# A change to a kernel

A Trainium2 kernel in raw Bass. Each change is traced through the code before it is run; then its result is given, and at the end why.

## The inputs

From the reference program:

~~~python
kernel_name = 'mk_recurrent_d2_jaxref_r8_94a98e'
~~~

The reference program's inputs, by name, type and shape:

~~~text
L0_attn_x: float32 [8, 512, 128]
L0_attn_Wq: float32 [128, 128]
L0_attn_Wk: float32 [128, 128]
L0_attn_Wv: float32 [128, 128]
L0_attn_Wo: float32 [128, 128]
L0_ffn_gate_w: float32 [8, 128]
L0_ffn_expert_w: float32 [8, 128, 128]
L1_attn_Wq: float32 [128, 128]
L1_attn_bq: float32 [128]
L1_attn_Wk: float32 [128, 128]
L1_attn_bk: float32 [128]
L1_attn_Wv: float32 [128, 128]
L1_attn_bv: float32 [128]
L1_attn_Wo: float32 [128, 128]
L1_attn_bo: float32 [128]
L1_attn_slopes: float32 [16]
L1_ffn_Wg: float32 [128, 8]
L1_ffn_W1: float32 [8, 128, 256]
L1_ffn_W2: float32 [8, 256, 128]
~~~

## The kernel

This version passes the check below. Parts that the changes do not touch are left out, as marked.

~~~python
from contextlib import ExitStack, contextmanager
import concourse.bass as bass
from concourse import mybir
F32 = mybir.dt.float32
BF16 = mybir.dt.bfloat16
ALU = mybir.AluOpType
ACT = mybir.ActivationFunctionType
AX = mybir.AxisListType
P = 128
BATCH, SEQ, D = 8, 512, 128
HEADS, DK = 16, 8
PAIRS, GROUPS = HEADS // 2, HEADS // 4
NBLK = SEQ // P
E = 8
F = 256
NF = F // P
LAYERS = (0, 1)
EPS = 1e-5
INV_SQRT_DK = 1.0 / float(DK) ** 0.5
MASKED = -1e30
TERMS = [(0, 0), (0, 1), (0, 2), (1, 0), (1, 1), (2, 0)]
BIAS_ROW = 2 * DK * len(TERMS)
MAX_ROW = P - 3
VW = 32
SCORE_UNITS = (1.0, 1.6)
PERIOD = PAIRS * sum(SCORE_UNITS)
SCORES_AT = (0.0, PERIOD + PAIRS * SCORE_UNITS[0])
PROBS_AT = (4.7, PERIOD + 12.7)
FIRST = 1.5
def evenly(t0, t1, steps):
    return [(t0 + (t1 - t0) * n / len(steps), s) for n, s in enumerate(steps)]
def expert_steps(l):
    out = [("bc", l, 0)]
    for e in range(E):
        if l == 0:
            out += ([("bc", 0, e + 1)] if e + 1 < E else []) + [("y0", 0, e)]
        else:
            out += [("h", 1, e, f) for f in range(NF)] + ([("bc", 1, e + 1)] if e + 1 < E else [])
            out += [("y1", 1, e, f) for f in range(NF)]
    return out
GATE_LINKS = (3, 5, 6, 5, 4)
def timeline():
    at = []
    for l in LAYERS:
        unit, t0, t1 = SCORE_UNITS[l], SCORES_AT[l], PROBS_AT[l]
        for p in range(PAIRS):
            at += evenly(t0 + p * unit, t0 + (p + 1) * unit, [("s", l, p, j, qb) for j in range(2) for qb in range(NBLK)])
        for g in range(GROUPS):
            at += [(t0 + 2 * (g + 1) * unit + 0.05, ("neg", l, g)), (t0 + 2 * (g + 1) * unit + 0.55, ("mT", l, g))]
            t, quarter = t1 + 2 * g * unit, unit / 2
            for kb in range(NBLK):
                at += evenly(t + kb * quarter, t + (kb + 1) * quarter, [("st", l, g, m, kb) for m in range(4)])
                at += [(t + (kb + 1) * quarter + 0.25, ("pv", l, g, kb))]
    front = [(1.55, ("load", 0)), (2.6, ("ln", 0)), (3.0, ("xn", 0)), (3.4, ("xnT", 0)),
             (3.8, ("proj", 0, "q")), (3.95, ("proj", 0, "qr")), (4.25, ("proj", 0, "k")), (4.4, ("proj", 0, "kr")),
             (4.7, ("gate", 0)), (5.5, ("ohT", 0)), (7.6, ("hi", 0, "q")), (8.0, ("hi", 0, "k")),
             (8.4, ("mid", 0, "q")), (8.8, ("mid", 0, "k")), (12.8, ("v", 0)), (16.2, ("keep", 0)),
             (21.6, ("silu", 0)), (22.0, ("gmul", 0))]
    front += evenly(12.9, 14.9, [("ext", 0, n) for n in range(len(TERMS))])
    front += evenly(12.95, 21.3, expert_steps(0))
    at += [(t - PERIOD, s) for t, s in front]
    at += evenly(14.3, 15.1, [("rcp", 0, c) for c in range(NBLK)])
    at += [(15.2, ("nrm", 0)), (15.8, ("wo", 0)), (16.0, ("xT", 0)), (16.3, ("ln", 1)), (16.7, ("xn", 1)),
           (17.1, ("xnT", 1)), (17.3, ("proj", 1, "q")), (17.35, ("gate", 1)), (17.5, ("proj", 1, "k")),
           (17.6, ("gexp", 1)), (17.7, ("hi", 1, "q")), (17.9, ("hi", 1, "k")), (18.4, ("mid", 1, "q")),
           (18.7, ("mid", 1, "k"))]
    at += evenly(18.0, 20.5, [("gate2", 1, n) for n in range(len(GATE_LINKS))])
    rear = [(1.6, ("ohT", 1)), (5.5, ("v", 1)), (9.0, ("hold", 1)), (12.0, ("silu", 1)), (12.2, ("gmul", 1))]
    rear += evenly(5.2, 7.2, [("ext", 1, n) for n in range(len(TERMS))])
    rear += evenly(1.8, 11.8, expert_steps(1))
    at += [(t + PERIOD, s) for t, s in rear]
    at += [(t + 2 * PERIOD, s) for t, s in evenly(6.5, 7.5, [("rcp", 1, c) for c in range(NBLK)])
           + [(7.6, ("nrm", 1)), (8.1, ("wo", 1)), (8.3, ("xT", 1))]]
    end = lambda t: FIRST + PERIOD * (1 + (t - FIRST) // PERIOD)
    for n, (t, s) in enumerate(at):
        if s[0] == "pv" and s[3] == NBLK - 1:
            last_exp = PROBS_AT[s[1]] + 2 * SCORE_UNITS[s[1]] * (s[2] + 1) - 1e-3
            at[n] = (min(t, end(last_exp) - 1e-4), s)
    return at
TIMELINE = timeline()
LAG = {s: int((t - FIRST) // PERIOD) for t, s in TIMELINE}
lag = LAG.__getitem__
IN_ORDER = [s for _, s in sorted(((t - FIRST) % PERIOD, s) for t, s in TIMELINE)]
def has(first, end, lag):
    return 0 <= first - lag and end - 1 - lag < BATCH
def schedule(first, end):
    return [s for s in IN_ORDER if has(first, end, lag(s))]
W_KINDS = ("xnT", "proj", "gate", "v", "ohT", "bc", "h", "mT", "wo", "xT")
class Segment:
    def __init__(self, first, end, before):
        self.first, self.end = first, end
        self.steps = schedule(first, end)
        self.uses, self.offset = {}, dict(before)
        for ring, kinds in (("work", W_KINDS), ("score", ("s",)), ("scoreT", ("st",))):
            self.uses[ring] = {s: n for n, s in enumerate(s for s in self.steps if s[0] in kinds)}
            before[ring] += len(self.uses[ring]) * (end - first)
        assert end - first == 1 or all(len(u) % 2 == 0 for u in self.uses.values())
def segments():
    before = {"work": 0, "score": 0, "scoreT": 0}
    lags = set(LAG.values())
    edges = list(range(min(lags), max(lags) + 1)) + list(range(BATCH + min(lags), BATCH + max(lags) + 1))
    return [Segment(first, end, before) for first, end in zip(edges, edges[1:])]
class Turn:
    def __init__(self, eng, seg, i, rises, rings):
        self.eng, self.seg, self.i, self.bases, self.waits = eng, seg, i, {}, 0
        self.looped = seg.end - seg.first > 1
        if self.looped:
            self.scratch = [eng.alloc_register(f"wait_value{n}") for n in range(8)]
            for per in sorted(set(rises) | {len(uses) // 2 for ring, uses in seg.uses.items() if ring in rings}):
                self.bases[per] = eng.alloc_register(f"iteration_times_{per}")
                eng.reg_mul(self.bases[per], i, per)
    def has(self, lag):
        return has(self.seg.first, self.seg.end, lag)
    def value(self, per, const):
        if not self.looped:
            assert self.i * per + const > 0
            return self.i * per + const
        assert self.seg.first * per + const > 0
        if const == 0:
            return self.bases[per]
        reg = self.scratch[self.waits % len(self.scratch)]
        self.waits += 1
        self.eng.reg_add(reg, self.bases[per], const)
        return reg
@contextmanager
def iterations(eng, seg, rises, rings=("work", "score", "scoreT")):
    if seg.end - seg.first > 1:
        with eng.Fori(seg.first, seg.end) as i:
            yield Turn(eng, seg, i, rises, rings)
    else:
        yield Turn(eng, seg, seg.first, (), ())
class Signal:
    def __init__(self, ctx, nc, name, per=1, credit=0):
        self.sem = ctx.enter_context(nc.semaphore(name))
        self.per, self.credit = per, credit
    def __call__(self, turn, lag, k=1):
        return self.sem, turn.value(self.per, self.credit + k - lag * self.per)
class Ring:
    def __init__(self, ctx, nc, name):
        self.name = name
        self.banks = [ctx.enter_context(nc.psum_tensor(f"{name}{i}", [P, SEQ], F32)) for i in range(2)]
        self.full = [ctx.enter_context(nc.semaphore(f"{name}_full{i}")) for i in range(2)]
        self.free = [ctx.enter_context(nc.semaphore(f"{name}_free{i}")) for i in range(2)]
    def place(self, turn, step):
        return turn.seg.offset[self.name] + turn.seg.uses[self.name][step]
    def count(self, turn, step, extra):
        per = len(turn.seg.uses[self.name]) // 2 if turn.looped else 0
        return turn.value(per, self.place(turn, step) // 2 + 1 + extra - per * turn.seg.first)
    def bank(self, turn, step):
        return self.banks[self.place(turn, step) % 2]
    def filled(self, turn, step):
        return self.full[self.place(turn, step) % 2], self.count(turn, step, 0)
    def freed(self, turn, step):
        return self.free[self.place(turn, step) % 2], self.count(turn, step, 0)
    def emptied(self, turn, step):
        return self.free[self.place(turn, step) % 2], self.count(turn, step, 1)
    def full_sem(self, turn, step):
        return self.full[self.place(turn, step) % 2]
    def free_sem(self, turn, step):
        return self.free[self.place(turn, step) % 2]
def two_layer_kernel(nc, x, wq0, wq0r, wk0, wk0r, wv0, wo0, gate0, expert0, wq1, wk1, wv1, wo1, gate1, w1, w2,
                     bq1, bk1, bv1, bo1, slopes, cos_t, sin_t, ident, causal, rank, select, key_rows, out):
    ctx = ExitStack()
    with ctx:
        def sb(name, shape, dt=F32):
            return ctx.enter_context(nc.sbuf_tensor(name, shape, dt))
        def sig(name, per=1, credit=0):
            return Signal(ctx, nc, name, per, credit)
        proj_w = {(0, "q"): sb("wq0_s", [P, D]), (0, "qr"): sb("wq0r_s", [P, D]), (0, "k"): sb("wk0_s", [P, D]),
                  (0, "kr"): sb("wk0r_s", [P, D]), (1, "q"): sb("wq1_s", [P, D]), (1, "k"): sb("wk1_s", [P, D])}
        wv_s = [sb("wv0_s", [P, D]), sb("wv1_s", [P, D])]
        wo_s = [sb("wo0_s", [P, D]), sb("wo1_s", [P, D])]
        gate_s = [sb("gate0_s", [P, E]), sb("gate1_s", [P, E])]
        expert_s = sb("expert_s", [P, E, D])
        w1_s = sb("w1_s", [P, E, F])
        w2_s = sb("w2_s", [P, E, NF, D])
        bq_s, bk_s, bo_s = sb("bq_s", [P, 1]), sb("bk_s", [P, 1]), sb("bo_s", [P, 1])
        bv_s = sb("bv_s", [P, D])
# ... lines 179 to 190 left out
        ln_rstd = [sb(f"ln_rstd{l}", [P, NBLK]) for l in LAYERS]
        xn = sb("xn", [P, NBLK, D])
        xnT = [sb(f"xnT{l}", [P, SEQ]) for l in LAYERS]
        rope_a = {n: sb(f"rope_a_{n}", [P, SEQ]) for n in "qk"}
        rope_b = {n: sb(f"rope_b_{n}", [P, SEQ]) for n in "qk"}
        full = {n: sb(f"full_{n}", [P, SEQ]) for n in "qk"}
        rest = rope_a
        parts = {n: sb(f"parts_{n}", [P, 3, SEQ], BF16) for n in "qk"}
        k_ext = [sb(f"k_ext{l}", [P, PAIRS, SEQ], BF16) for l in LAYERS]
        q_ext = [[sb(f"q_ext{l}_{j}", [P, PAIRS, SEQ], BF16) for j in range(2)] for l in LAYERS]
# ... lines 201 to 204 left out
        NEG_ROWS = 3 * 2 * NBLK
# ... lines 206 to 212 left out
        causal_s = stage[:, 4352:4352 + P]
        o_quad = sb("o_quad", [P, GROUPS, SEQ])
        o_heads = [sb(f"o_heads{l}", [P, SEQ]) for l in LAYERS]
        o_den = [sb(f"o_den{l}", [P, SEQ]) for l in LAYERS]
# ... lines 217 to 222 left out
        comb3_b = sb("comb3_b", [P, NBLK, 3, E], BF16)
        ohT = [sb("ohT0", [E, SEQ], BF16), sb("ohT1", [3 * E, SEQ], BF16)]
        x_e = [sb(f"x_e{i}", [P, SEQ]) for i in range(2)]
        hid = [sb(f"hid{i}", [P, SEQ]) for i in range(2)]
        y_s, y_sig = sb("y_s", [P, SEQ]), sb("y_sig", [P, SEQ])
        g_s = [sb(f"g_s{l}", [P, SEQ]) for l in LAYERS]
        W, S, T = Ring(ctx, nc, "work"), Ring(ctx, nc, "score"), Ring(ctx, nc, "scoreT")
        o_ps = ctx.enter_context(nc.psum_tensor("o_ps", [P, SEQ], F32))
        y_ps = ctx.enter_context(nc.psum_tensor("y_ps", [P, SEQ], F32))
        def per_layer(name, per=1):
            return [sig(f"{name}_{l}", per) for l in LAYERS]
        first_in, staged_in, rest_in, consts_cast, slope_step, zeroed, ones_set, static_rows = (
            ctx.enter_context(nc.semaphore(n)) for n in
# ... lines 236 to 241 left out
        EXT_DMAS = 3 * len(TERMS)
        ext_done = per_layer("ext_done", 16 * EXT_DMAS)
        GATE_OPS = (5, 2 + sum(GATE_LINKS))
        gate_step = [sig(f"gate_step_{l}", GATE_OPS[l]) for l in LAYERS]
        gate_exp = sig("gate_exp")
        y_full = per_layer("y_full")
        neg_step = per_layer("neg_step", 4 * GROUPS)
        mrow_in = [[sig(f"mrow_in{l}_{i}", 32 * GROUPS // 2) for i in range(2)] for l in LAYERS]
        mask_done = sig("mask_done", GROUPS * NBLK)
        pv_done = per_layer("pv_done", GROUPS)
        o_out = per_layer("o_out", GROUPS)
        o_moved = per_layer("o_moved", 16 * 8)
        rcp_done, nrm_done = per_layer("rcp_done", NBLK), per_layer("nrm_done")
# ... lines 255 to 257 left out
        LOADS = [[(ident_s[:], ident), (proj_w[0, "q"][:], wq0), (proj_w[0, "qr"][:], wq0r), (proj_w[0, "k"][:], wk0),
                  (proj_w[0, "kr"][:], wk0r), (gate_s[0][:], gate0), (cos_s[:], cos_t), (sin_s[:], sin_t),
                  (rank_s[:], rank), (wv_s[0][:], wv0)],
                 [(select_s, select), (causal_s, causal), (keyrow_s, key_rows), (slope_s[:, 0:1], slopes)],
# ... lines 262 to 264 left out
        N_FIRST, N_STAGED, N_REST = (16 * len(group) for group in LOADS)
        N_CASTS = 6
        N_ZERO = 6
        N_STATIC = 16 * (3 + 2 * 6)
        SEGMENTS = segments()
        def before_group(t, l, grp, g):
            if grp >= 2:
                return [(l, grp - 2, g)]
            other = (0, grp + 2, g - 1) if l == 1 else (1, grp + 2, g + 2)
            same = (l, grp + 2, g + 1)
            return [c for c in (other, same) if t.has(c[2])][:1]
        def before_layer(t, l, g):
            other = (0, g - 1) if l == 1 else (1, g + 2)
            return [c for c in (other, (l, g + 1)) if t.has(c[1])][:1]
        def keys_of(l, qb):
            return P * (qb + 1) if l == 0 else SEQ
        def first_query(l, kb):
            return P * kb if l == 0 else 0
        block = ctx.enter_context(nc.Block())
        @block.sync
        def _(sp):
# ... lines 286 to 290 left out
            sp.wait_ge(consts_cast, N_CASTS)
            over_pairs = lambda rows: keyrowb_s[rows].unsqueeze(1).to_broadcast([rows.stop - rows.start, PAIRS, SEQ])
            for l in LAYERS:
                sp.dma_start(k_ext[l][MAX_ROW:P], over_pairs(slice(6, 9))).then_inc(static_rows, 16)
# ... lines 295 to 299 left out
            for seg in SEGMENTS:
                with iterations(sp, seg, (1, 2, NBLK), ("work", "scoreT")) as t:
                    for step in seg.steps:
                        kind, l, g = step[0], step[1], lag(step)
                        if kind == "ext":
                            n = step[2]
                            waits = []
                            if n == 0:
                                waits.append(lo_done[l](t, g, 2))
                                if t.has(g + 1):
                                    waits.append(T.filled(t, ("st", l, GROUPS - 1, 3, NBLK - 1)))
                            for wait in waits:
                                sp.wait_ge(*wait)
                            qp, kp = TERMS[n]
                            row = 2 * DK * n
                            sp.dma_start(k_ext[l][row:row + 2 * DK], parts["k"][:, kp, :]).then_inc(ext_done[l].sem, 16)
                            for j in range(2):
                                sp.dma_start(q_ext[l][j][row + DK * j:row + DK * j + DK],
                                             parts["q"][64 * j:64 * j + 64, qp, :]).then_inc(ext_done[l].sem, 16)
                        elif kind == "mT":
                            grp = step[2]
                            sp.wait_ge(*W.emptied(t, step))
                            for j in range(2):
                                dst = q_ext[l][j][MAX_ROW:P, 2 * grp:2 * grp + 2, :].rearrange("r a (k n) -> r (a k) n", k=NBLK)
                                sp.dma_start(dst, neg_row[grp % 2][NEG_ROWS * j:NEG_ROWS * (j + 1), :])\
                                  .then_inc(mrow_in[l][grp % 2].sem, 16)
                        elif kind == "pv" and step[2:] == (GROUPS - 1, NBLK - 1):
                            sp.wait_ge(*o_out[l](t, g, GROUPS))
                            for m in range(4):
                                to = slice(32 * m, 32 * m + 32)
                                sp.dma_start(o_heads[l][to], o_quad[32 * m:32 * m + DK]).then_inc(o_moved[l].sem, 16)
                                sp.dma_start(o_den[l][to], o_quad[32 * m + DK:32 * m + 2 * DK]).then_inc(o_moved[l].sem, 16)
                        elif kind == "load" and seg.first >= 0:
                            if t.has(g + 1):
                                copied = kept(t, g + 1)
                                sp.wait_ge(zeroed, N_ZERO)
                                sp.wait_ge(*copied)
                            sp.dma_start(x_in[:], x[t.i - g]).then_inc(x_loaded.sem, 16)
                        elif kind == "xT" and l == 1:
                            sum_done = W.emptied(t, step)
                            sp.wait_ge(zeroed, N_ZERO)
# ... lines 341 to 344 left out
        def _(pe):
            pe.wait_ge(first_in, N_FIRST)
            def steps(t):
                for step in t.seg.steps:
                    kind, l, g = step[0], step[1], lag(step)
                    if kind in W_KINDS:
                        bank = W.bank(t, step)
                        bank_b = bank[:].bitcast(BF16)
                        full_sem = W.full_sem(t, step)
                    if t.seg.first == -1:
                        if step == ("ohT", 0):
                            pe.wait_ge(consts_cast, N_CASTS)
                        elif step == ("bc", 0, 0):
                            pe.wait_ge(rest_in, N_REST)
                        elif step == ("s", 0, 0, 0, 0):
                            pe.wait_ge(static_rows, N_STATIC)
                            pe.wait_ge(ones_set, 2)
                    if kind == "xnT":
                        pe.wait_ge(*xn_done[l](t, g))
                        pe.wait_ge(*W.freed(t, step))
                        for k in range(NBLK):
                            mm = pe.transpose(bank[:, P * k:P * k + P], xn[:, k, :], ident_s[:])
                        mm.then_inc(full_sem, 1)
                    elif kind == "proj":
                        pe.wait_ge(*W.emptied(t, ("xnT", l)))
                        pe.wait_ge(*W.freed(t, step))
                        pe.matmul(bank[:], proj_w[l, step[2]][:], xnT[l][:], start=True, stop=True).then_inc(full_sem, 1)
                    elif kind in ("gate", "v"):
                        rhs, n = (gate_s[l], E) if kind == "gate" else (wv_s[l], P)
                        if kind == "gate" or l == 0:
                            pe.wait_ge(*W.emptied(t, ("xnT", l)))
                        pe.wait_ge(*W.freed(t, step))
                        for k in range(NBLK):
                            mm = pe.matmul(bank[:, n * k:n * k + n], xnT[l][:, P * k:P * k + P], rhs[:], start=True, stop=True)
                        mm.then_inc(full_sem, 1)
                    elif kind == "ohT":
                        pe.wait_ge(*gate_step[l](t, g, GATE_OPS[l]))
                        pe.wait_ge(*W.freed(t, step))
                        rows = ohT[l].shape[0]
                        for k in range(NBLK):
                            src = onehot_b[:, k, :] if l == 0 else comb3_b[:, k, :, :].rearrange("p a e -> p (a e)")
                            mm = pe.transpose(bank_b[0:rows, P * k:P * k + P], src, identb_s[:])
                        mm.then_inc(full_sem, 1)
                    elif kind == "bc":
                        e = step[2]
                        pe.wait_ge(*W.emptied(t, ("ohT", l)))
                        pe.wait_ge(*W.freed(t, step))
                        pe.matmul(bank[:], selectb_s[0:ohT[l].shape[0], e, :], ohT[l][:], start=True, stop=True)\
                          .then_inc(full_sem, 1)
                    elif kind == "y0":
                        e = step[2]
                        pe.wait_ge(*W.emptied(t, ("bc", 0, e)))
                        if e == 0 and t.has(1):
                            pe.wait_ge(*g_done[1](t, 1))
# ... lines 399 to 401 left out
                    elif kind == "h":
                        e, f = step[2:]
                        pe.wait_ge(*W.emptied(t, ("bc", 1, e)))
                        pe.wait_ge(*W.freed(t, step))
                        pe.matmul(bank[:], w1_s[:, e, P * f:P * f + P], x_e[e % 2][:], start=True, stop=True).then_inc(full_sem, 1)
                    elif kind == "y1":
                        e, f = step[2:]
                        pe.wait_ge(*W.emptied(t, ("h", 1, e, f)))
                        if e == 0 and f == 0 and t.has(0):
                            pe.wait_ge(*y_read(t, 0))
                        mm = pe.matmul(y_ps[:], w2_s[:, e, f, :], hid[f][:], start=e == 0 and f == 0, stop=e == E - 1 and f == NF - 1)
                        if e == E - 1 and f == NF - 1:
                            mm.then_inc(y_full[1].sem, 1)
                    elif kind == "s":
# ... lines 416 to 424 left out
                        mm.then_inc(S.full_sem(t, step), 1)
                    elif kind == "mT":
                        grp = step[2]
                        split, freed = neg_step[l](t, g, 4 * grp + 4), W.freed(t, step)
# ... lines 429 to 433 left out
                    elif kind == "st":
                        grp, m, kb = step[2:]
                        p, j = 2 * grp + m // 2, m % 2
                        if m == 0 and kb == 0:
                            pe.wait_ge(*mrow_in[l][grp % 2](t, g, 32 * (grp // 2 + 1)))
                        pe.wait_ge(*T.freed(t, step))
                        n = first_query(l, kb)
                        pe.matmul(T.bank(t, step)[:, n:SEQ], k_ext[l][:, p, P * kb:P * kb + P], q_ext[l][j][:, p, n:SEQ],
                                  start=True, stop=True).then_inc(T.full_sem(t, step), 1)
                    elif kind == "pv":
                        grp, kb = step[2:]
                        if l == 0:
                            pe.wait_ge(*mask_done(t, g, NBLK * grp + kb + 1))
                        pe.wait_ge(*T.emptied(t, ("st", l, grp, 3, kb)))
                        if kb == 0 and grp > 0:
                            pe.wait_ge(*o_out[l](t, g, grp))
                        if kb == 0 and grp == 0:
                            for l2, g2 in before_layer(t, l, g):
                                pe.wait_ge(*o_out[l2](t, g2, GROUPS))
                        n = first_query(l, kb)
                        for m in range(4):
                            mm = pe.matmul(o_ps[32 * m:32 * m + VW, n:SEQ], v_ext[l][:, kb, 4 * grp + m, :],
                                           probs[:, kb, m, n:SEQ], start=kb == 0, stop=kb == NBLK - 1)
                        if kb == NBLK - 1:
                            mm.then_inc(pv_done[l].sem, 1)
                    elif kind == "wo":
                        pe.wait_ge(*nrm_done[l](t, g))
                        pe.wait_ge(*W.freed(t, step))
                        pe.matmul(bank[:], wo_s[l][:], o_heads[l][:], start=True, stop=True).then_inc(full_sem, 1)
                    elif kind == "xT":
                        pe.wait_ge(*W.emptied(t, ("wo", l)))
                        pe.wait_ge(*W.freed(t, step))
                        for k in range(NBLK):
                            mm = pe.transpose(bank[:, P * k:P * k + P], g_s[l][:, P * k:P * k + P], ident_s[:])
                        mm.then_inc(full_sem, 1)
            for seg in SEGMENTS:
                with iterations(pe, seg, (1, NBLK, GATE_OPS[0], GATE_OPS[1], 4 * GROUPS, 16 * GROUPS, 16 * EXT_DMAS)) as turn:
                    steps(turn)
        @block.scalar
        def _(act):
            act.wait_ge(ones_set, 2)
            def steps(t):
                for step in t.seg.steps:
                    kind, l, g = step[0], step[1], lag(step)
                    if t.seg.first == 0 and step == ("st", 0, 0, 0, 0):
                        act.wait_ge(static_rows, N_STATIC)
                        act.wait_ge(rest_in, N_REST)
                    if kind == "xnT":
                        act.wait_ge(*W.filled(t, step))
                        nc.scalar.copy(xnT[l][:], W.bank(t, step)[:]).then_inc(W.free_sem(t, step), 1)
                    elif kind == "proj" and l == 1:
                        bias = {"q": bq_s, "k": bk_s}[step[2]]
                        if step[2] == "q" and t.has(-1):
                            act.wait_ge(*rest_done[0](t, -1, 2))
                        act.wait_ge(*W.filled(t, step))
                        nc.scalar.activation(full[step[2]][:], W.bank(t, step)[:], ACT.Identity, bias=bias[:, 0:1])\
                          .then_inc(W.free_sem(t, step), 1)
                    elif kind == "hi":
                        i = "qk".index(step[2])
                        if i == 0 and l == 1 and t.has(-1):
                            act.wait_ge(*ext_done[0](t, -1, 16 * EXT_DMAS))
                        if i == 0 and l == 0 and t.has(1):
                            act.wait_ge(*ext_done[1](t, 1, 16 * EXT_DMAS))
                        act.wait_ge(*(full_done(t, g, i + 1) if l == 0 else W.emptied(t, ("proj", 1, step[2]))))
                        nc.scalar.copy(parts[step[2]][:, 0, :], full[step[2]][:]).then_inc(hi_done[l].sem, 1)
                    elif kind == "mid":
                        i = "qk".index(step[2])
                        act.wait_ge(*rest_done[l](t, g, i + 1))
                        nc.scalar.copy(parts[step[2]][:, 1, :], rest[step[2]][:]).then_inc(mid_done[l].sem, 1)
                    elif kind == "v" and l == 0:
                        if t.has(g + 1):
                            act.wait_ge(*pv_done[0](t, g + 1, GROUPS))
                        act.wait_ge(*W.filled(t, step))
                        nc.scalar.copy(v_ext[0][:, :, :, 0:DK], W.bank(t, step)[:].rearrange("p (k h d) -> p k h d", k=NBLK, h=HEADS))\
                          .then_inc(W.free_sem(t, step), 1)
                    elif kind == "gexp":
                        act.wait_ge(*gate_step[1](t, g, 2))
                        nc.scalar.activation(lg["exp"][:], g_shift[:], ACT.Exp).then_inc(gate_exp.sem, 1)
                    elif kind == "ohT":
                        act.wait_ge(*W.filled(t, step))
                        nc.scalar.copy(ohT[l][:], W.bank(t, step)[:].bitcast(BF16)[0:ohT[l].shape[0], 0:SEQ])\
                          .then_inc(W.free_sem(t, step), 1)
                    elif kind == "h":
                        act.wait_ge(*W.filled(t, step))
                        nc.scalar.activation(hid[step[3]][:], W.bank(t, step)[:], ACT.Relu).then_inc(W.free_sem(t, step), 1)
                    elif kind == "mT":
                        grp = step[2]
                        act.wait_ge(*W.filled(t, step))
# ... lines 522 to 525 left out
                    elif kind == "st":
                        grp, m, kb = step[2:]
                        n = first_query(l, kb)
                        act.wait_ge(*T.filled(t, step))
                        nc.scalar.activation(probs[:, kb, m, n:SEQ], T.bank(t, step)[:, n:SEQ], ACT.Exp,
                                             scale=INV_SQRT_DK).then_inc(T.free_sem(t, step), 1)
                    elif kind == "pv" and step[3] == NBLK - 1:
                        grp = step[2]
                        act.wait_ge(*pv_done[l](t, g, grp + 1))
# ... lines 535 to 537 left out
                        nc.scalar.copy(o_quad[:, grp, :], o_ps[:]).then_inc(o_out[l].sem, 1)
                    elif kind == "silu":
                        if l == 0:
                            act.wait_ge(*y_read(t, g))
                        else:
                            act.wait_ge(*y_full[1](t, g))
                        nc.scalar.activation(y_sig[:], (y_s if l == 0 else y_ps)[:], ACT.Tanh, scale=0.5).then_inc(tanh_done[l].sem, 1)
            for seg in SEGMENTS:
                with iterations(act, seg, (1, 2, NBLK, GATE_OPS[1], 16 * GROUPS, 16 * 8, 16 * EXT_DMAS), ("work", "scoreT")) as turn:
                    steps(turn)
        @block.vector
        def _(dve):
# ... lines 550 to 573 left out
            def over_experts(t):
                return t[:].unsqueeze(2).to_broadcast([P, NBLK, E])
            def ln_variance(t, l, g):
                if l == 0:
                    dve.wait_ge(*x_loaded(t, g, 16))
                else:
                    dve.wait_ge(*W.emptied(t, ("xT", 0)))
                for k in range(NBLK):
                    dve.bn_stats(ln_stat[l][:, k, :], ln_src[l][:, k, :]).then_inc(stat_done[l].sem, 1)
# ... lines 583 to 589 left out
            def ln_apply(t, l, g):
                dve.wait_ge(*rstd_done[l](t, g))
                if l == 1 and t.has(-1):
                    dve.wait_ge(*W.filled(t, ("xnT", 0)))
                for k in range(NBLK):
                    ins = dve.tensor_scalar(xn[:, k, :], ln_src[l][:, k, :], ln_mv[l][:, k, 0:1], ln_rstd[l][:, k:k + 1],
                                            ALU.subtract, ALU.mult)
                ins.then_inc(xn_done[l].sem, 1)
            def gate_stage(t, l, g, stage):
                count = [0 if stage == 0 else 2 + sum(GATE_LINKS[:stage - 1])]
                def link(ins):
                    count[0] += 1
                    ins.then_inc(gate_step[l].sem, 1)
                    dve.wait_ge(*gate_step[l](t, g, count[0]))
                def first_max(src, mx, vmx, onehot):
                    link(dve.tensor_reduce(mx[:], src[:], AX.X, ALU.max))
                    link(dve.tensor_tensor(lg["eq"][:], src[:], over_experts(mx), ALU.is_equal))
                    link(dve.tensor_tensor(lg["val"][:], lg["eq"][:], rank_s[:], ALU.mult))
                    link(dve.tensor_reduce(vmx[:], lg["val"][:], AX.X, ALU.max))
                    link(dve.tensor_tensor(onehot[:], lg["val"][:], over_experts(vmx), ALU.is_equal))
                if stage == 0:
                    step = ("gate", l)
                    dve.wait_ge(*W.filled(t, step))
                    dve.tensor_copy(lg["logit"][:], W.bank(t, step)[:, 0:NBLK * E].rearrange("p (k e) -> p k e", e=E))\
                       .then_inc(W.free_sem(t, step), 1)
                    dve.wait_ge(*W.emptied(t, step))
                    if l == 0:
                        first_max(lg["logit"], lgs["max"], lgs["vmax"], onehot_b)
                    else:
                        link(dve.tensor_reduce(lgs["max"][:], lg["logit"][:], AX.X, ALU.max))
                        link(dve.tensor_tensor(g_shift[:], lg["logit"][:], over_experts(lgs["max"]), ALU.subtract))
# ... lines 621 to 631 left out
                elif stage == 4:
# ... lines 633 to 636 left out
                    link(dve.tensor_tensor(lg["comb"][:], lg["prob2"][:], over_experts(lgs["rcsum"]), ALU.mult))
                else:
                    link(dve.tensor_copy(comb3_b[:, :, 0, :], lg["comb"][:]))
                    link(dve.tensor_tensor(lg["rem"][:], lg["comb"][:], comb3_b[:, :, 0, :], ALU.subtract))
                    link(dve.tensor_copy(comb3_b[:, :, 1, :], lg["rem"][:]))
                    link(dve.tensor_tensor(comb3_b[:, :, 2, :], lg["rem"][:], comb3_b[:, :, 1, :], ALU.subtract))
                if l == 1 and stage > 0:
                    assert count[0] == 2 + sum(GATE_LINKS[:stage])
            def steps(t):
                for step in t.seg.steps:
                    kind, l, g = step[0], step[1], lag(step)
                    if t.seg.first == -1 and step == ("proj", 0, "q"):
                        set_up_scores()
                    if kind == "ln":
                        ln_variance(t, l, g)
                    elif kind == "xn":
                        ln_apply(t, l, g)
                    elif kind == "proj" and l == 0:
                        name, rotated = step[2][0], len(step[2]) == 2
                        if step[2] == "q" and t.has(g + 2):
                            dve.wait_ge(*lo_done[1](t, g + 2, 2))
                        dve.wait_ge(*W.filled(t, step))
                        dve.tensor_tensor((rope_b if rotated else rope_a)[name][:], W.bank(t, step)[:],
                                          (sin_s if rotated else cos_s)[:], ALU.mult).then_inc(W.free_sem(t, step), 1)
                    elif kind == "gate":
                        gate_stage(t, l, g, 0)
                    elif kind == "gate2":
                        gate_stage(t, l, g, step[2] + 1)
                    elif kind == "v" and l == 1:
                        if t.has(g + 1):
                            dve.wait_ge(*pv_done[1](t, g + 1, GROUPS))
                        dve.wait_ge(*W.filled(t, step))
                        dve.tensor_tensor(v_ext[1][:, :, :, 0:DK], W.bank(t, step)[:].rearrange("p (k h d) -> p k h d", k=NBLK, h=HEADS),
                                          bv_s[:].rearrange("p (o h d) -> p o h d", o=1, h=HEADS).to_broadcast([P, NBLK, HEADS, DK]),
                                          ALU.add).then_inc(W.free_sem(t, step), 1)
                    elif kind == "bc":
                        e = step[2]
                        dve.wait_ge(*W.filled(t, step))
                        dve.tensor_tensor(x_e[e % 2][:], xnT[l][:], W.bank(t, step)[:], ALU.mult).then_inc(W.free_sem(t, step), 1)
                    elif kind == "s":
                        p, j, qb = step[2:]
# ... lines 678 to 682 left out
                        dve.tensor_reduce(neg_max[grp % 2][:, j, p % 2, qb:qb + 1], S.bank(t, step)[:, 0:keys_of(l, qb)],
                                          AX.X, ALU.max, negate=True).then_inc(S.free_sem(t, step), 1)
                    elif kind == "silu":
                        if l == 0:
                            dve.wait_ge(*y_full[0](t, g))
                            dve.tensor_tensor(y_s[:], y_ps[:], xnT[0][:], ALU.add).then_inc(y_read.sem, 1)
                    elif kind == "gmul":
                        dve.wait_ge(*tanh_done[l](t, g))
                        dve.tensor_scalar(y_sig[:], y_sig[:], 0.5, 0.5, ALU.mult, ALU.add).then_inc(sig_done[l].sem, 1)
                        if l == 1:
                            dve.wait_ge(*sig_done[1](t, g))
                            dve.tensor_tensor(g_s[1][:], y_ps[:], y_sig[:], ALU.mult).then_inc(g_done[1].sem, 1)
                    elif kind == "rcp":
                        c = step[2]
                        if c == 0:
                            dve.wait_ge(*o_moved[l](t, g, 16 * 8))
                        part = o_den[l][:, P * c:P * c + P]
                        dve.reciprocal(part, part).then_inc(rcp_done[l].sem, 1)
                    elif kind == "wo":
                        dve.wait_ge(*g_done[l](t, g))
                        dve.wait_ge(*W.filled(t, step))
                        if l == 0:
                            dve.tensor_tensor(g_s[0][:], W.bank(t, step)[:], g_s[0][:], ALU.mult).then_inc(W.free_sem(t, step), 1)
                        else:
                            dve.scalar_tensor_tensor(out=g_s[1][:], in0=W.bank(t, step)[:], scalar=bo_s[:, 0:1], in1=g_s[1][:],
                                                     op0=ALU.add, op1=ALU.mult).then_inc(W.free_sem(t, step), 1)
                    elif kind == "xT":
                        dve.wait_ge(*W.filled(t, step))
                        if l == 1:
                            dve.wait_ge(*out_stored(t, g, 0))
                            dve.wait_ge(*held(t, g))
                        else:
                            dve.wait_ge(*kept(t, g))
                        if l == 0 and t.has(1):
# ... lines 717 to 719 left out
            for seg in SEGMENTS:
                with iterations(dve, seg, (1, 2, NBLK, GATE_OPS[0], GATE_OPS[1], 16, 4 * GROUPS, 16 * 8), ("work", "score")) as turn:
                    steps(turn)
        @block.gpsimd
        def _(pool):
# ... lines 725 to 729 left out
            def steps(t):
                for step in t.seg.steps:
                    kind, l, g = step[0], step[1], lag(step)
                    if kind == "ln":
                        if t.seg.first == -1:
# ... lines 735 to 737 left out
                    elif kind == "proj" and len(step[2]) == 2:
                        name = step[2][0]
                        pool.wait_ge(*W.emptied(t, ("proj", 0, name)))
                        pool.wait_ge(*W.emptied(t, step))
                        if name == "q" and t.has(1):
# ... lines 743 to 807 left out
_ORDER = ["x", "wq0", "wq0r", "wk0", "wk0r", "wv0", "wo0", "gate0", "expert0", "wq1", "wk1", "wv1", "wo1", "gate1",
          "w1", "w2", "bq1", "bk1", "bv1", "bo1", "slopes", "cos_t", "sin_t", "ident", "causal", "rank", "select",
          "key_rows"]
def kernel(**inputs):
# ... lines 812 to 815 left out
    def shaped(v):
        return np.ascontiguousarray(v)
    qk = np.array([(2 * p + j) * DK + d for j in range(2) for d in range(DK) for p in range(PAIRS)])
# ... lines 819 to 859 left out
    args = [nc.dram_tensor(f"in_{n}", ins[n].shape, F32, kind="ExternalInput").ap() for n in _ORDER]
    out = nc.dram_tensor("out", (BATCH, P, NBLK, D), F32, kind="ExternalOutput").ap()
# ... lines 862 to 866 left out
~~~

## The check

Each version is built for the chip and then run in the instruction-level simulator with its race detector on. The run must end, and the outputs must be finite and agree with the reference within bounds. A version can fail by a data race, a semaphore race, a deadlock, NaN or inf, wrong values, a read of memory that it has not written, or a refusal by the build. The simulator fills memory that was never written with NaN and refuses most reads of bytes that still belong to an earlier tile. The race detector takes semaphore waits and drains, with what follows from them, as order. Queue order serves between TensorE's matmuls and transposes, except in the row-tile case below; on another engine it does not order a compute instruction's write after an earlier compute instruction's read, whatever the distance. It also counts as data races, when nothing orders them, two engines on one PSUM bank and 32-partition quadrant, reads included; two matmuls from different row tiles of one tiling mode into one bank and quadrant; and two Pool instructions in which different Q7 cores both read or both write the same 16 partitions, the cores being counted from each operand's start partition. A wait on an engine's compute instruction covers its earlier compute instructions. Most reads of SBUF or PSUM bytes last written under another tensor's name are refused, padding included.

## Change 1, to the kernel above

~~~diff
--- before.py
+++ after.py
@@ -25,18 +25,33 @@
 SCORE_UNITS = (1.0, 1.6)
 PERIOD = PAIRS * sum(SCORE_UNITS)
 SCORES_AT = (0.0, PERIOD + PAIRS * SCORE_UNITS[0])
-PROBS_AT = (4.7, PERIOD + 12.7)
-FIRST = 1.5
+AT = {
+    "probs0": 4.7, "probs1": 12.7, "neg": 0.05, "mT": 0.55, "pv0": 0.25, "pv1": 0.25,
+    "front": {"load": 1.55, "ln": 2.6, "xn": 3.0, "xnT": 3.4, "q": 3.8, "qr": 3.95, "k": 4.25, "kr": 4.4, "gate": 4.7,
+              "ohT": 5.5, "hi_q": 7.6, "hi_k": 8.0, "mid_q": 8.4, "mid_k": 8.8, "v": 12.8, "keep": 16.2,
+              "silu": 21.6, "gmul": 22.0, "ext": 12.9, "ext_end": 14.9, "experts": 13.2, "experts_end": 21.3,
+              "bc": 0.4, "y": 0.0},
+    "mid": {"rcp": 14.3, "rcp_end": 15.1, "nrm": 15.2, "wo": 15.8, "xT": 16.0, "ln": 16.3, "xn": 16.7, "xnT": 17.1,
+            "q": 17.3, "gate": 17.35, "k": 17.5, "gexp": 17.6, "hi_q": 17.7, "hi_k": 17.9, "mid_q": 18.4,
+            "mid_k": 18.7, "gate2": 18.0, "gate2_end": 20.5},
+    "rear": {"ohT": 1.6, "v": 5.5, "hold": 9.0, "silu": 12.0, "gmul": 12.2, "ext": 5.2, "ext_end": 7.2,
+             "experts": 2.2, "experts_end": 11.9, "bc": 0.5, "h": 0.0, "y": 0.75},
+    "last": {"rcp": 6.5, "rcp_end": 7.5, "nrm": 7.6, "wo": 8.1, "xT": 8.3},
+}
+PROBS_AT = (AT["probs0"], PERIOD + AT["probs1"])
+FIRST = PROBS_AT[1] + 2 * (GROUPS - 1) * SCORE_UNITS[1] - 2 * PERIOD
 def evenly(t0, t1, steps):
     return [(t0 + (t1 - t0) * n / len(steps), s) for n, s in enumerate(steps)]
-def expert_steps(l):
-    out = [("bc", l, 0)]
+def expert_steps(l, when):
+    each, out = (when["experts_end"] - when["experts"]) / E, []
     for e in range(E):
+        t = when["experts"] + e * each
+        out += [(t - when["bc"], ("bc", l, e))]
         if l == 0:
-            out += ([("bc", 0, e + 1)] if e + 1 < E else []) + [("y0", 0, e)]
+            out += [(t + when["y"], ("y0", 0, e))]
         else:
-            out += [("h", 1, e, f) for f in range(NF)] + ([("bc", 1, e + 1)] if e + 1 < E else [])
-            out += [("y1", 1, e, f) for f in range(NF)]
+            out += evenly(t + when["h"], t + when["h"] + each / 2, [("h", 1, e, f) for f in range(NF)])
+            out += evenly(t + when["y"], t + when["y"] + each / 2, [("y1", 1, e, f) for f in range(NF)])
     return out
 GATE_LINKS = (3, 5, 6, 5, 4)
 def timeline():
@@ -46,41 +61,37 @@
         for p in range(PAIRS):
             at += evenly(t0 + p * unit, t0 + (p + 1) * unit, [("s", l, p, j, qb) for j in range(2) for qb in range(NBLK)])
         for g in range(GROUPS):
-            at += [(t0 + 2 * (g + 1) * unit + 0.05, ("neg", l, g)), (t0 + 2 * (g + 1) * unit + 0.55, ("mT", l, g))]
+            scored = t0 + 2 * (g + 1) * unit
+            at += [(scored + AT["neg"], ("neg", l, g)), (scored + AT["mT"], ("mT", l, g))]
             t, quarter = t1 + 2 * g * unit, unit / 2
             for kb in range(NBLK):
                 at += evenly(t + kb * quarter, t + (kb + 1) * quarter, [("st", l, g, m, kb) for m in range(4)])
-                at += [(t + (kb + 1) * quarter + 0.25, ("pv", l, g, kb))]
-    front = [(1.55, ("load", 0)), (2.6, ("ln", 0)), (3.0, ("xn", 0)), (3.4, ("xnT", 0)),
-             (3.8, ("proj", 0, "q")), (3.95, ("proj", 0, "qr")), (4.25, ("proj", 0, "k")), (4.4, ("proj", 0, "kr")),
-             (4.7, ("gate", 0)), (5.5, ("ohT", 0)), (7.6, ("hi", 0, "q")), (8.0, ("hi", 0, "k")),
-             (8.4, ("mid", 0, "q")), (8.8, ("mid", 0, "k")), (12.8, ("v", 0)), (16.2, ("keep", 0)),
-             (21.6, ("silu", 0)), (22.0, ("gmul", 0))]
-    front += evenly(12.9, 14.9, [("ext", 0, n) for n in range(len(TERMS))])
-    front += evenly(12.95, 21.3, expert_steps(0))
-    at += [(t - PERIOD, s) for t, s in front]
-    at += evenly(14.3, 15.1, [("rcp", 0, c) for c in range(NBLK)])
-    at += [(15.2, ("nrm", 0)), (15.8, ("wo", 0)), (16.0, ("xT", 0)), (16.3, ("ln", 1)), (16.7, ("xn", 1)),
-           (17.1, ("xnT", 1)), (17.3, ("proj", 1, "q")), (17.35, ("gate", 1)), (17.5, ("proj", 1, "k")),
-           (17.6, ("gexp", 1)), (17.7, ("hi", 1, "q")), (17.9, ("hi", 1, "k")), (18.4, ("mid", 1, "q")),
-           (18.7, ("mid", 1, "k"))]
-    at += evenly(18.0, 20.5, [("gate2", 1, n) for n in range(len(GATE_LINKS))])
-    rear = [(1.6, ("ohT", 1)), (5.5, ("v", 1)), (9.0, ("hold", 1)), (12.0, ("silu", 1)), (12.2, ("gmul", 1))]
-    rear += evenly(5.2, 7.2, [("ext", 1, n) for n in range(len(TERMS))])
-    rear += evenly(1.8, 11.8, expert_steps(1))
-    at += [(t + PERIOD, s) for t, s in rear]
-    at += [(t + 2 * PERIOD, s) for t, s in evenly(6.5, 7.5, [("rcp", 1, c) for c in range(NBLK)])
-           + [(7.6, ("nrm", 1)), (8.1, ("wo", 1)), (8.3, ("xT", 1))]]
-    end = lambda t: FIRST + PERIOD * (1 + (t - FIRST) // PERIOD)
-    for n, (t, s) in enumerate(at):
-        if s[0] == "pv" and s[3] == NBLK - 1:
-            last_exp = PROBS_AT[s[1]] + 2 * SCORE_UNITS[s[1]] * (s[2] + 1) - 1e-3
-            at[n] = (min(t, end(last_exp) - 1e-4), s)
+                pv = t + (kb + 1) * quarter + AT[f"pv{l}"]
+                if kb == NBLK - 1:
+                    iteration_end = FIRST + PERIOD * (1 + (t + 2 * unit - 1e-3 - FIRST) // PERIOD)
+                    pv = min(pv, iteration_end - 1e-4)
+                at += [(pv, ("pv", l, g, kb))]
+    front, mid, rear, last = AT["front"], AT["mid"], AT["rear"], AT["last"]
+    early = [(front[k], (k, 0)) for k in ("load", "ln", "xn", "xnT", "gate", "ohT", "v", "keep", "silu", "gmul")]
+    early += [(front[n], ("proj", 0, n)) for n in ("q", "qr", "k", "kr")]
+    early += [(front[f"{k}_{n}"], (k, 0, n)) for k in ("hi", "mid") for n in "qk"]
+    early += evenly(front["ext"], front["ext_end"], [("ext", 0, n) for n in range(len(TERMS))]) + expert_steps(0, front)
+    at += [(t - PERIOD, s) for t, s in early]
+    at += evenly(mid["rcp"], mid["rcp_end"], [("rcp", 0, c) for c in range(NBLK)])
+    at += [(mid[k], (k, 0)) for k in ("nrm", "wo", "xT")] + [(mid[k], (k, 1)) for k in ("ln", "xn", "xnT", "gate", "gexp")]
+    at += [(mid[n], ("proj", 1, n)) for n in "qk"] + [(mid[f"{k}_{n}"], (k, 1, n)) for k in ("hi", "mid") for n in "qk"]
+    at += evenly(mid["gate2"], mid["gate2_end"], [("gate2", 1, n) for n in range(len(GATE_LINKS))])
+    late = [(rear[k], (k, 1)) for k in ("ohT", "v", "hold", "silu", "gmul")]
+    late += evenly(rear["ext"], rear["ext_end"], [("ext", 1, n) for n in range(len(TERMS))]) + expert_steps(1, rear)
+    at += [(t + PERIOD, s) for t, s in late]
+    end = evenly(last["rcp"], last["rcp_end"], [("rcp", 1, c) for c in range(NBLK)]) + [(last[k], (k, 1)) for k in ("nrm", "wo", "xT")]
+    at += [(t + 2 * PERIOD, s) for t, s in end]
     return at
 TIMELINE = timeline()
 LAG = {s: int((t - FIRST) // PERIOD) for t, s in TIMELINE}
-lag = LAG.__getitem__
 IN_ORDER = [s for _, s in sorted(((t - FIRST) % PERIOD, s) for t, s in TIMELINE)]
+def lag(step):
+    return LAG[step]
 def has(first, end, lag):
     return 0 <= first - lag and end - 1 - lag < BATCH
 def schedule(first, end):
~~~

### Trace

1. The diff, hunk by hunk.
 - `AT` replaces the literal times. `PROBS_AT` reads from it, and `FIRST` becomes an expression.
 - `expert_steps(l, when)` now yields timed pairs. It moves `bc`, `y0`, `h` and `y1`, which use the work ring, `x_e`, `hid` and `y_ps`.
 - `timeline` is rebuilt from the table. The `pv` clamp moves into its loop, and `end` becomes a list.
 - `lag` becomes a function over `LAG`.
 - No engine instruction, shape, buffer or semaphore is edited. Only program order, ring places and lags can move.

2. Does `FIRST` still equal 1.5, and do steps on the boundary keep their lag? PERIOD is 8·2.6 = 20.8 and `PROBS_AT[1]` = 33.5, so `FIRST` = 33.5 + 9.6 − 41.6 = 1.5. The step `("st",1,3,0,0)` has t = 33.5 + 2·3·1.6, formed from the same products. The subtraction of 2·PERIOD is exact for operands this close, so t − FIRST is exactly 2·PERIOD, giving lag 2 at phase 0. The step sits on the boundary by construction and falls on the intended side.

3. Is every step still emitted, once? The early list has ten single kinds, four projections, hi/mid for q and k, six `ext`, 8 `bc` and 8 `y0`. The mid list has 4 `rcp`, three layer-0 kinds, five layer-1 kinds, two projections, hi/mid and five `gate2`. The late list has five kinds, six `ext`, 8 `bc`, 16 `h` and 16 `y1`. The end list has 4 `rcp`, nrm, wo and xT. Each key read exists in its sub-table, and the set matches the old one. In `has`, the parameter `lag` shadows the function harmlessly; `schedule` calls the global.

4. The clamp on `pv`. For layer 1, group 2: t = 39.9 and t + 3.2 − 0.001 = 43.099, so (43.099 − 1.5)//20.8 = 1. `iteration_end` is 43.1 and `pv` = min(43.35, 43.0999) = 43.0999, lag 1 as before. Layer 0, group 3: t = 10.7, pv = 12.95, and the iteration ends at 22.3, so there is no clamp. Layer 1, group 3: 43.1 + 3.45 = 46.55, lag 2. These are the same values as the removed post-pass.

5. Lags and segments. Layer-0 `bc` 0 is at 12.8 − 20.8 = −8, lag −1; `y0` 7 is at 20.2875 − 20.8, lag −1. Layer-1 `bc` 0 is at 1.7 + 20.8 = 22.5, past 22.3, so lag 1; `("ohT",1)` at 22.4 precedes it in the same iteration. The last `y1` is at about 11.74 + 20.8, before `silu` at 12.0. All lags lie in −1..2, so edges are −1,0,1,2,7,8,9,10 and the looped segment is 2..7. Ring totals are unchanged, so the evenness assertion and the offsets hold. `W.emptied(t, ("ohT", l))` and `W.emptied(t, ("bc", ...))` still name steps of one iteration with an earlier phase.

6. Layer-1 expert order. each = 9.7/8 = 1.2125. With t = 2.2 + 1.2125e, `h` falls at t and t + 0.303, the next `bc` at t + 0.7125, and `y1` at t + 0.75 and t + 1.053. For e = 0: bc0 1.7, h 2.2, 2.503, bc1 2.9125, y 2.95, 3.253, then h of e = 1 at 3.4125. That is the old relative order. Could ScalarE overwrite `hid[f]` while the previous `y1` reads it? It waits on `W.filled` of `h`, a PE matmul issued after that `y1`, and the wait covers earlier PE instructions. That closes it.

7. Layer-0 order does change. each = 1.0125: bc0 12.8, y0 at 13.2, bc1 13.8125, y0 at 14.2125, up to bc7 19.8875 and y0 7 20.2875. The old list issued `bc` e+1 before `y0` e. Question: is `x_e[e % 2]` safe? VectorE writes it after `W.filled` of `bc` e, and PE issued that matmul after `y0` e−1, hence after `y0` e−2, the last reader of that half. PE reads it after `W.emptied(t, ("bc", 0, e))`. The overlap shrinks and the order is stronger.

8. `x_e` and `y_ps` across layers. In phase (t − 1.5), layer 1 spans 0.2 to about 10.24 and layer 0 spans 11.3 to 18.79, so they do not interleave. `y0` 0 at 11.7 waits on `g_done[1](t, 1)`, produced by `gmul` at 10.7. Layer-1 `y1` 0 at 1.45 waits on `y_read(t, 0)`, produced by `silu` at 20.1 of the previous iteration. Both producers precede their waits.

9. The riskiest spot: `bc` 0 of layer 0 now sits at 13.2 − 0.4, which ties with or falls just below `("v",0)` at 12.8. Even on a tie the tuple puts `bc` first, so work-ring order becomes bc0, v instead of v, bc0. ScalarE's `v` waits on `pv_done[0](t, g + 1, GROUPS)`, and that `pv` is at phase 11.45, after `v` at 11.3. Does PE reach it? PE must pass bc0, v and `("st",1,0,1,0)` at 11.4. bc0's bank was last used by `h` 7,1 (9.49) and v's by `mT` 1,0 (10.25), both emptied by ScalarE before its `v`. The `st` at 11.4 needs the bank of `("st",0,3,3,3)` (11.075), emptied before `v` too. The next work step, bc1, comes at 12.31, after the `pv`. No printed wait forms a cycle. The `mask_done` producer on Pool is in lines left out, but no Pool step time is changed.

10. Start-up. In segment −1 PE waits for `rest_in` at `("bc",0,0)`, now ahead of `v` rather than after it. `wv0` is in the first group, awaited at PE's start, so `v` loses nothing. `bc` still follows `ohT`, where `consts_cast` is awaited. ScalarE's `v` skips its `pv_done` wait there, since `t.has(0)` is false.

11. `wo` 1 at phase 6.6 and `xT` 1 at 6.8 now have `y1` 4,1 (6.603) and `h` 5,0 (6.7625) between them. `xT` waits on `W.emptied` of `wo`, evacuated by VectorE after bc5 (6.26), which PE has already filled. This closes too. Ring places are computed from `seg.uses` identically on every engine, and full increments come from PE alone. Free increments on one bank are ordered by the next fill's `W.freed` wait.

12. Weighing. The change is a table refactor with slightly moved expert times. Arithmetic, lags and step sets are kept, and the reorderings stay covered by ring waits. The riskiest new access is bc0 ahead of `v`, closed by the earlier evacuations of `h` and `mT` on ScalarE, and for `x_e` by `W.filled` of `bc`. The forecast is that it passes, with small residual risk in the unprinted Pool steps.

Verdict before the run: it passes the check (chance of passing: 91 in 100).

### Result

The version passed the check.

## Why change 1 passed

A near version deadlocked:

~~~text
DeadlockException: Deadlock detected!
simulate(): machine quiescent with 14 timeline(s) still parked — deadlock:
  Core 0: PE waits for ACT, ACT waits for PE.
  The program has branches, so an instruction said to be still to come may never run.
  Core 0: PE is stuck at I-1149 (EventSemaphore, just before kernel.py:403): work_free1 (Sem103) is 22 and must be >= 23. ACT I-5278 (TensorCopy, kernel.py:525) would add 1, but ACT is stuck at it; 94 more instructions would add to it.
  Core 0: ACT is stuck at I-5278 (TensorCopy, kernel.py:525): work
~~~

From that version to this one:

~~~diff
--- before.py
+++ after.py
@@ -36,5 +36,5 @@
             "mid_k": 18.7, "gate2": 18.0, "gate2_end": 20.5},
     "rear": {"ohT": 1.6, "v": 5.5, "hold": 9.0, "silu": 12.0, "gmul": 12.2, "ext": 5.2, "ext_end": 7.2,
-             "experts": 2.1, "experts_end": 11.9, "bc": 0.5, "h": 0.0, "y": 0.75},
+             "experts": 2.2, "experts_end": 11.9, "bc": 0.5, "h": 0.0, "y": 0.75},
     "last": {"rcp": 6.5, "rcp_end": 7.5, "nrm": 7.6, "wo": 8.1, "xT": 8.3},
 }
~~~

The weak place is the order of `("ohT", 1)` and `("bc", 1, 0)`. PE issues both in program order, and `bc` begins with `pe.wait_ge(*W.emptied(t, ("ohT", l)))`. That wait needs ScalarE's copy into `ohT[l]`, which itself waits for PE's transposes.

`IN_ORDER` must therefore put `ohT` first. It sorts `((t - FIRST) % PERIOD, s)`, so equal times fall back on the step tuple, and `"bc"` sorts before `"ohT"`. Here `"experts": 2.2` less `"bc": 0.5` gives 1.7, after `"ohT": 1.6`. The original had 1.8 against 1.6.

In the near version 2.1 − 0.5 = 1.6 ties, and `bc` goes first. PE then waits for a copy whose source it has not yet produced. The message fits: PE is held on `work_free1` at 22, needing 23, and the ScalarE TensorCopy that would add 1 is itself stuck. By line count, the two blamed lines are the `bc` matmul and the `nc.scalar.copy(ohT[l][:], ...)`. The one differing line is the `experts` value.

The deciding rule, that a queue stuck at a wait never reaches a later producer on the same queue, is shown by the code and the message. The near version on a chip: not run.

The trace in hindsight. Step 5 decided it: it places layer-1 `bc` 0 at 22.5, notes that `("ohT",1)` at 22.4 precedes it, and ties this to the `W.emptied` waits. Step 12 ranks bc0 ahead of `v` as riskiest; the near run points to step 5's pair, which has a margin of 0.1. Step 9 applied the tuple tie-break to layer 0, but nobody applied it to the layer-1 pair.

Step 9's list of what PE must pass omits `("s", 1, 3, 0, 0)`, also at phase 33.6 − 22.3 = 11.3; the pass shows it blocks nothing. Steps 9 and 12 leave Pool's `mask_done` work open because its lines are left out. The result settles both for the simulator.

To carry over. When a change to time constants regenerates program order by sorting, compare each consumer's time with its same-queue producer's, and resolve exact ties by the sort's secondary key.
